# A change to a kernel

A Trainium2 kernel in raw Bass. Each change is traced through the code before it is run; then its result is given, and at the end why.

## The reference

~~~python
import numpy as np
import jax
import jax.numpy as jnp
def _softmax(x, axis=-1):
    return jax.nn.softmax(x, axis=axis)
def _gelu(x):
    return jax.nn.gelu(x, approximate=True)
def _silu(x):
    return jax.nn.silu(x)
def _sigmoid(x):
    return jax.nn.sigmoid(x)
def _layernorm(x, axis=-1, eps=1e-05):
    m = jnp.mean(x, axis=axis, keepdims=True)
    v = jnp.var(x, axis=axis, keepdims=True)
    return (x - m) / jnp.sqrt(v + eps)
def _scatter_add(tgt, idx, src, axis=0):
    return tgt.at[idx].add(src)
def _segment_sum(src, seg, n):
    return jax.ops.segment_sum(src, seg, n)
kernel_name = 'mk_rec_standalone_d1_rec_r8_047562'
def setup_inputs(seed: int=0):
    np.random.seed(seed)
    _w = jnp.asarray
    def _rec_inputs():
        import jax
        import jax.numpy as jnp
        _rk = jax.random.key(seed)
        r_x = -0.000521161 + 1.00038 * jax.random.normal(jax.random.fold_in(_rk, 1), (2048, 26, 32), jnp.float32)
        return r_x
    r_x = _rec_inputs()
    def _L0_rec_setup():
        import jax, jax.numpy as jnp
        import numpy as np
        FIELD_SIZE = 26
        EMBED_DIM = 32
        _I, _J = np.triu_indices(FIELD_SIZE, k=1)
        NUM_PAIRS = _I.shape[0]
        key = jax.random.key(seed)
        k1, k2, k3 = jax.random.split(key, 3)
        B = 512
        x = jax.random.normal(k1, (B, FIELD_SIZE, EMBED_DIM), dtype=jnp.float32)
        W = jax.random.normal(k2, (NUM_PAIRS, EMBED_DIM, EMBED_DIM), dtype=jnp.float32) * (1.0 / np.sqrt(EMBED_DIM))
        b = jax.random.normal(k3, (NUM_PAIRS, EMBED_DIM), dtype=jnp.float32) * 0.01
        return {'x': x, 'W': W, 'b': b}
    _L0_rec_all = _L0_rec_setup()
    _L0_rec_in = {k: v for k, v in _L0_rec_all.items() if k in ('W', 'b')}
    del _L0_rec_all
    return {'r_x': r_x, 'L0_rec_W': _L0_rec_in['W'], 'L0_rec_b': _L0_rec_in['b']}
def reference(r_x, L0_rec_W, L0_rec_b):
    import jax
    import jax.numpy as jnp
    def _L0_rec_ref(x, W, b):
        import jax, jax.numpy as jnp
        import numpy as np
        FIELD_SIZE = 26
        EMBED_DIM = 32
        _I, _J = np.triu_indices(FIELD_SIZE, k=1)
        NUM_PAIRS = _I.shape[0]
        i_idx = jnp.asarray(_I)
        j_idx = jnp.asarray(_J)
        v_i = x[:, i_idx, :]
        v_j = x[:, j_idx, :]
        t = jnp.einsum('bpd,ped->bpe', v_i, W) + b[None, :, :]
        return t * v_j
    y = _L0_rec_ref(r_x, L0_rec_W, L0_rec_b)
    return y
_drawn_inputs = setup_inputs
def setup_inputs(seed=0):
    import zlib
    import numpy as np
    out = dict(_drawn_inputs(seed))
    spreads = {}
    factors = {'L0_rec_b': 5.587}
    for name, (base, spread) in spreads.items():
        noise = np.random.default_rng([zlib.crc32(name.encode()), seed]).standard_normal(out[name].shape)
        drawn = base * np.exp(spread * noise) if base else spread * noise
        out[name] = jnp.asarray(drawn.astype(out[name].dtype))
    for name, factor in factors.items():
        out[name] = (out[name] * factor).astype(out[name].dtype)
    return out
~~~

## The kernel

This version passes the check below.

~~~python
import concourse.bass as bass
from concourse import mybir
from contextlib import ExitStack
def pairwise_bilinear_kernel(nc: bass.Bass, x: bass.AP, W: bass.AP, b: bass.AP, out: bass.AP):
    fp32 = mybir.dt.float32
    bf16 = mybir.dt.bfloat16
    ALU = mybir.AluOpType
    ACT = mybir.ActivationFunctionType
    P = 128
    BATCH, F, D = x.shape
    PAIRS = F * (F - 1) // 2
    TILES = BATCH // P
    COLS = PAIRS * D
    ROWG = P // D
    XG = (F + ROWG - 1) // ROWG
    BANK = 512
    SLOTS = 4
    def npairs(i):
        return F - 1 - i
    x_col = [min(g * P, F * D - P) for g in range(XG)]
    row_group = [(i * D - x_col[i // ROWG]) // D for i in range(F)]
    first_pair = [sum(npairs(k) for k in range(i)) for i in range(F)]
    w_first = [sum(npairs(k) for k in range(i) if row_group[k] == row_group[i]) for i in range(F)]
    W_BLOCKS = max(w_first[i] + npairs(i) for i in range(F))
    VEC, GPS, TRN = "v", "g", "t"
    UNITS = [((i,), GPS if i in (3, 7, 11, 15) else VEC) for i in range(18)]
    UNITS.insert(12, ((), TRN))
    UNITS += [((18, 22), GPS), ((19, 23), VEC), ((20,), VEC), ((21,), VEC), ((24,), VEC)]
    assert len(UNITS) % SLOTS == 0
    NU = len(UNITS)
    vec_upto = [sum(o == VEC for _, o in UNITS[:u + 1]) for u in range(NU)]
    gps_upto = [sum(o == GPS for _, o in UNITS[:u + 1]) for u in range(NU)]
    mm_upto = [sum(o != TRN for _, o in UNITS[:u + 1]) for u in range(NU)]
    NV, NG, NM = vec_upto[-1], gps_upto[-1], mm_upto[-1]
    TU = UNITS.index(((), TRN))
    CHUNKS = [(0, 4), (4, 8), (8, 14), (14, F - 1)]
    NC = len(CHUNKS)
    chunk_of = {i: c for c, (lo, hi) in enumerate(CHUNKS) for i in range(lo, hi)}
    def last_unit(c):
        return max(u for u, (fields, _) in enumerate(UNITS) if any(chunk_of[i] == c for i in fields))
    x_rows = x.rearrange("(t p) f d -> t p (f d)", p=P)
    out_rows = out.rearrange("(t p) c e -> t p (c e)", p=P)
    BR = 104
    assert COLS % BR == 0
    BC = COLS // BR
    b_flat = b.rearrange("c e -> (c e)")
    parts_dram = nc.dram_tensor("bias_parts", [3, COLS], bf16, kind="Internal").ap()
    ctx = ExitStack()
    with ctx:
        def sb(name, shape, dt):
            return ctx.enter_context(nc.sbuf_tensor(name, shape, dt))
        def sem(name):
            return ctx.enter_context(nc.semaphore(name))
        x_sb = [sb(f"x_sb{h}", [P, F * D], fp32) for h in range(2)]
        xT = [sb(f"xT{h}", [P, XG * P], fp32) for h in range(2)]
        out_sb = [sb(f"out_sb{h}", [P, COLS], fp32) for h in range(2)]
        t_sb = [sb(f"t_sb{n}", [P, 2 * BANK], fp32) for n in range(2)]
        W_sb = sb("W_sb", [P, W_BLOCKS * D], fp32)
        W_raw = sb("W_raw", [P, W_BLOCKS * D], fp32)
        bias_rows = sb("bias_rows", [P, COLS], bf16)
        ones = sb("ones", [P, P], bf16)
        ident = sb("ident", [P, P], fp32)
        b_sb = sb("b_sb", [BR, BC], fp32)
        b_rest = sb("b_rest", [BR, BC], fp32)
        b_parts = sb("b_parts", [BR, 3, BC], bf16)
        slot = [ctx.enter_context(nc.psum_tensor(f"slot{s}", [P, 2 * BANK], fp32)) for s in range(SLOTS)]
        x_in = [sem(f"x_in{h}") for h in range(2)]
        w_in = sem("w_in")
        w_turned = sem("w_turned")
        b_in = sem("b_in")
        b_split = sem("b_split")
        parts_out = sem("parts_out")
        bias_in = sem("bias_in")
        ones_set = sem("ones_set")
        ident_set = sem("ident_set")
        x_turned = sem("x_turned")
        xT_ready = sem("xT_ready")
        mm_done = sem("mm_done")
        vec_done = sem("vec_done")
        act_done = sem("act_done")
        gps_done = sem("gps_done")
        stored = [[sem(f"stored{h}_{c}") for c in range(NC)] for h in range(2)]
        block = ctx.enter_context(nc.Block())
        def later(n):
            return not isinstance(n, int) or n > 0
        def over_tiles(eng, tile_steps):
            for h in range(2):
                tile_steps(h, 0, h, True)
            with eng.Fori(1, TILES // 2 - 1) as k:
                for h in range(2):
                    tile_steps(k * 2 + h, k, h, True)
            for h in range(2):
                tile_steps(TILES - 2 + h, TILES // 2 - 1, h, h == 0)
        @block.sync
        def _(sp):
            sp.dma_start(b_sb[:, :], b_flat.rearrange("(r c) -> r c", r=BR)).then_inc(b_in, 16)
            for h in range(2):
                sp.dma_start(x_sb[h][:, :], x_rows[h, :, :]).then_inc(x_in[h], 16)
            sp.wait_ge(b_split, 4)
            sp.dma_start(parts_dram.rearrange("k (r c) -> r k c", r=BR), b_parts[:, :, :]).then_inc(parts_out, 16)
            sp.wait_ge(parts_out, 16)
            for q in range(ROWG):
                sp.dma_start(bias_rows[D * q:D * q + 3, :], parts_dram[:, :]).then_inc(bias_in, 16)
            def store(k, h):
                t = 2 * k + h
                ends = [last_unit(c) for c in range(NC)]
                steps = [(t * P * COLS + first_pair[lo] * D, t * NV + vec_upto[u], t * NG + gps_upto[u])
                         for (lo, _), u in zip(CHUNKS, ends)]
                if not isinstance(k, int):
                    for at, vec, gps in steps:
                        for value in (at * 4, vec, gps):
                            sp.compute_val(value)
                for c, (lo, hi) in enumerate(CHUNKS):
                    a, z = first_pair[lo] * D, first_pair[hi] * D
                    at, vec, gps = steps[c]
                    sp.wait_ge(vec_done, vec)
                    sp.wait_ge(gps_done, gps)
                    sp.dma_start(bass.AP(out.tensor, at, [[COLS, P], [1, z - a]]),
                                 out_sb[h][:, a:z]).then_inc(stored[h][c], 16)
            def next_load(t, h):
                sp.dma_start(x_sb[h][:, :], x_rows[t + 2, :, :]).then_inc(x_in[h], 16)
            for h in range(2):
                store(0, h)
                next_load(h, h)
            with sp.Fori(1, TILES // 2 - 1) as k:
                for h in range(2):
                    store(k, h)
                    next_load(k * 2 + h, h)
            for h in range(2):
                store(TILES // 2 - 1, h)
            for h in range(2):
                for c in range(NC):
                    sp.wait_ge(stored[h][c], 16 * (TILES // 2))
        @block.gpsimd
        def _(pool):
            nc.gpsimd.memset(ident[:, :], 0.0).then_inc(ident_set, 1)
            pool.wait_ge(ident_set, 1)
            nc.gpsimd.affine_select(out=ident[:, :], in_=ident[:, :], compare_op=ALU.not_equal, fill=1.0,
                                    base=0, pattern=[[-1, P]], channel_multiplier=1).then_inc(ident_set, 1)
            def tile_steps(t, k, h, more):
                pool.wait_ge(x_in[h], k * 16 + 16)
                if later(k):
                    for c in range(NC):
                        pool.wait_ge(stored[h][c], k * 16)
                for u, (fields, owner) in enumerate(UNITS):
                    if owner != GPS:
                        continue
                    n = gps_upto[u] - 1
                    pool.wait_ge(act_done, t * NG + gps_upto[u])
                    at = 0
                    for i in fields:
                        w = npairs(i) * D
                        a = first_pair[i] * D
                        last = nc.gpsimd.tensor_tensor(out_sb[h][:, a:a + w], t_sb[(h * NG + n) % 2][:, at:at + w],
                                                       x_sb[h][:, (i + 1) * D:F * D], ALU.mult)
                        at += w
                    last.then_inc(gps_done, 1)
            over_tiles(pool, tile_steps)
        @block.scalar
        def _(act):
            for i in range(F - 1):
                q, a, n = row_group[i], w_first[i] * D, npairs(i)
                p0 = first_pair[i]
                act.dma_start(W_raw[D * q:D * q + D, a:a + n * D].rearrange("e (c d) -> e c d", d=D),
                              W[p0:p0 + n, :, :].rearrange("c e d -> e c d")).then_inc(w_in, 16)
            def turn_out(h, tile):
                act.wait_ge(x_turned, tile + 1)
                nc.scalar.activation(xT[h][:, :], slot[TU % SLOTS][:, 0:XG * P], ACT.Copy).then_inc(xT_ready, 1)
            turn_out(0, 0)
            def tile_steps(t, k, h, more):
                for u, (fields, owner) in enumerate(UNITS):
                    if owner == TRN and more:
                        turn_out(1 - h, t + 1)
                    if owner == GPS:
                        n = gps_upto[u] - 1
                        w = sum(npairs(i) for i in fields) * D
                        act.wait_ge(mm_done, t * NM + mm_upto[u])
                        if later(t) or n >= 2:
                            act.wait_ge(gps_done, t * NG + n - 1)
                        nc.scalar.activation(t_sb[(h * NG + n) % 2][:, 0:w], slot[u % SLOTS][:, 0:w],
                                             ACT.Copy).then_inc(act_done, 1)
            over_tiles(act, tile_steps)
        @block.vector
        def _(dve):
            nc.vector.memset(ones[:, :], 1.0).then_inc(ones_set, 1)
            dve.wait_ge(b_in, 16)
            nc.vector.tensor_copy(b_parts[:, 0, :], b_sb[:, :]).then_inc(b_split, 1)
            dve.wait_ge(b_split, 1)
            nc.vector.tensor_tensor(b_rest[:, :], b_sb[:, :], b_parts[:, 0, :], ALU.subtract).then_inc(b_split, 1)
            dve.wait_ge(b_split, 2)
            nc.vector.tensor_copy(b_parts[:, 1, :], b_rest[:, :]).then_inc(b_split, 1)
            dve.wait_ge(b_split, 3)
            nc.vector.tensor_tensor(b_parts[:, 2, :], b_rest[:, :], b_parts[:, 1, :], ALU.subtract).then_inc(b_split, 1)
            dve.wait_ge(w_in, 16 * (F - 1))
            for q in range(ROWG):
                n = max(w_first[i] + npairs(i) for i in range(F - 1) if row_group[i] == q) * D
                rows = slice(D * q, D * q + D)
                nc.vector.transpose(W_sb[rows, 0:n], W_raw[rows, 0:n]).then_inc(w_turned, 1)
            def tile_steps(t, k, h, more):
                dve.wait_ge(x_in[h], k * 16 + 16)
                free = set()
                for u, (fields, owner) in enumerate(UNITS):
                    if owner != VEC:
                        continue
                    dve.wait_ge(mm_done, t * NM + mm_upto[u])
                    at = 0
                    for i in fields:
                        if later(k) and chunk_of[i] not in free:
                            free.add(chunk_of[i])
                            dve.wait_ge(stored[h][chunk_of[i]], k * 16)
                        w = npairs(i) * D
                        a = first_pair[i] * D
                        last = nc.vector.tensor_tensor(out_sb[h][:, a:a + w], slot[u % SLOTS][:, at:at + w],
                                                       x_sb[h][:, (i + 1) * D:F * D], ALU.mult)
                        at += w
                    last.then_inc(vec_done, 1)
            over_tiles(dve, tile_steps)
        @block.tensor
        def _(pe):
            def turn_x(s, h):
                for g in range(XG):
                    last = nc.tensor.transpose(slot[s][:, g * P:(g + 1) * P], x_sb[h][:, x_col[g]:x_col[g] + P],
                                               ident[:, :])
                last.then_inc(x_turned, 1)
            pe.wait_ge(ident_set, 2)
            pe.wait_ge(x_in[0], 16)
            turn_x(TU % SLOTS, 0)
            pe.wait_ge(ones_set, 1)
            pe.wait_ge(w_turned, ROWG)
            pe.wait_ge(bias_in, 16 * ROWG)
            def tile_steps(t, k, h, more):
                pe.wait_ge(xT_ready, t + 1)
                for u, (fields, owner) in enumerate(UNITS):
                    v = (u - SLOTS) % NU
                    tv = t if u >= SLOTS else t - 1
                    if u >= SLOTS or later(t):
                        if UNITS[v][1] == VEC:
                            pe.wait_ge(vec_done, tv * NV + vec_upto[v])
                        elif UNITS[v][1] == GPS:
                            pe.wait_ge(act_done, tv * NG + gps_upto[v])
                        elif more:
                            pe.wait_ge(xT_ready, tv + 2)
                    if owner == TRN:
                        if more:
                            pe.wait_ge(x_in[1 - h], k * 16 + 16 + 16 * h)
                            turn_x(u % SLOTS, 1 - h)
                        continue
                    at = 0
                    for i in fields:
                        q = row_group[i]
                        rows = slice(D * q, D * q + D)
                        bias = slice(D * q, D * q + 3)
                        done = 0
                        w = npairs(i) * D
                        while done < w:
                            m = min(w - done, BANK - at % BANK)
                            ps = slot[u % SLOTS][:, at:at + m]
                            a = first_pair[i] * D + done
                            nc.tensor.matmul(ps, ones[bias, :], bias_rows[bias, a:a + m], start=True, stop=False)
                            a = w_first[i] * D + done
                            g = i // ROWG
                            last = nc.tensor.matmul(ps, xT[h][rows, g * P:(g + 1) * P], W_sb[rows, a:a + m],
                                                    start=False, stop=True)
                            done += m
                            at += m
                    last.then_inc(mm_done, 1)
            over_tiles(pe, tile_steps)
_INS = ['r_x', 'L0_rec_W', 'L0_rec_b']
def kernel(**inputs):
    import numpy as _np
    import concourse.bacc as _bacc
    from concourse import mybir as _mybir
    from concourse.bass_utils import run_bass_kernel_spmd as _run
    nc = _bacc.Bacc("TRN2", target_bir_lowering=False, num_devices=1)
    arrays, args = {}, []
    for name in _INS:
        a = _np.ascontiguousarray(inputs[name])
        arrays[f"in_{name}_dram"] = a
        args.append(nc.dram_tensor(f"in_{name}_dram", a.shape, _mybir.dt.from_np(a.dtype), kind="ExternalInput").ap())
    batch, _, dim = inputs['r_x'].shape
    shape = (batch, inputs['L0_rec_W'].shape[0], dim)
    out = nc.dram_tensor("out_0_dram", shape, _mybir.dt.float32, kind="ExternalOutput").ap()
    pairwise_bilinear_kernel(nc, *args, out)
    r = _run(nc, [arrays], core_ids=[0])
    return r.results[0]["out_0_dram"]
~~~

## The check

Each version is built for the chip and then run in the instruction-level simulator with its race detector on. The run must end, and the outputs must be finite and agree with the reference within bounds. A version can fail by a data race, a semaphore race, a deadlock, NaN or inf, wrong values, a read of memory that it has not written, or a refusal by the build. The simulator fills memory that was never written with NaN and refuses most reads of bytes that still belong to an earlier tile. The race detector takes semaphore waits and drains, with what follows from them, as order. Queue order serves between TensorE's matmuls and transposes, except in the row-tile case below; on another engine it does not order a compute instruction's write after an earlier compute instruction's read, whatever the distance. It also counts as data races, when nothing orders them, two engines on one PSUM bank and 32-partition quadrant, reads included; two matmuls from different row tiles of one tiling mode into one bank and quadrant; and two Pool instructions in which different Q7 cores both read or both write the same 16 partitions, the cores being counted from each operand's start partition. A wait on an engine's compute instruction covers its earlier compute instructions. Most reads of SBUF or PSUM bytes last written under another tensor's name are refused, padding included.

## Change 1, to the kernel above

~~~diff
--- before.py
+++ after.py
@@ -3,6 +3,7 @@
 from contextlib import ExitStack
 def pairwise_bilinear_kernel(nc: bass.Bass, x: bass.AP, W: bass.AP, b: bass.AP, out: bass.AP):
     fp32 = mybir.dt.float32
+    fp32r = mybir.dt.float32r
     bf16 = mybir.dt.bfloat16
     ALU = mybir.AluOpType
     ACT = mybir.ActivationFunctionType
@@ -11,39 +12,60 @@
     PAIRS = F * (F - 1) // 2
     TILES = BATCH // P
     COLS = PAIRS * D
-    ROWG = P // D
-    XG = (F + ROWG - 1) // ROWG
     BANK = 512
     SLOTS = 4
-    def npairs(i):
-        return F - 1 - i
-    x_col = [min(g * P, F * D - P) for g in range(XG)]
-    row_group = [(i * D - x_col[i // ROWG]) // D for i in range(F)]
-    first_pair = [sum(npairs(k) for k in range(i)) for i in range(F)]
-    w_first = [sum(npairs(k) for k in range(i) if row_group[k] == row_group[i]) for i in range(F)]
-    W_BLOCKS = max(w_first[i] + npairs(i) for i in range(F))
-    VEC, GPS, TRN = "v", "g", "t"
-    UNITS = [((i,), GPS if i in (3, 7, 11, 15) else VEC) for i in range(18)]
-    UNITS.insert(12, ((), TRN))
-    UNITS += [((18, 22), GPS), ((19, 23), VEC), ((20,), VEC), ((21,), VEC), ((24,), VEC)]
-    assert len(UNITS) % SLOTS == 0
-    NU = len(UNITS)
-    vec_upto = [sum(o == VEC for _, o in UNITS[:u + 1]) for u in range(NU)]
-    gps_upto = [sum(o == GPS for _, o in UNITS[:u + 1]) for u in range(NU)]
-    mm_upto = [sum(o != TRN for _, o in UNITS[:u + 1]) for u in range(NU)]
-    NV, NG, NM = vec_upto[-1], gps_upto[-1], mm_upto[-1]
-    TU = UNITS.index(((), TRN))
-    CHUNKS = [(0, 4), (4, 8), (8, 14), (14, F - 1)]
+    PARTS = P // D
+    def pairs_of(lo, hi):
+        return sum(F - 1 - i for i in range(lo, hi))
+    first_pair = [pairs_of(0, i) for i in range(F)]
+    VEC, GPS = "v", "g"
+    UNITS = [(0, 1, VEC), (1, 2, VEC), (2, 3, VEC), (3, 4, GPS), (4, 5, VEC), (5, 6, VEC), (6, 7, VEC),
+             (7, 8, GPS), (8, 9, VEC), (9, 10, VEC), (10, 12, VEC), (12, 14, VEC), (14, 16, GPS),
+             (16, 18, VEC), (18, 21, GPS), (21, F - 1, GPS)]
+    assert all(pairs_of(lo, hi) * D <= 2 * BANK for lo, hi, _ in UNITS)
+    NG = sum(o == GPS for _, _, o in UNITS)
+    gps_upto = [sum(o == GPS for _, _, o in UNITS[:u + 1]) for u in range(len(UNITS))]
+    T_COLS = max(pairs_of(lo, hi) * D for lo, hi, o in UNITS if o == GPS)
+    PIECES = [(0, 7), (7, 13), (13, 19), (19, F - 1)]
+    assert all((hi - lo) * P <= 2 * BANK for lo, hi in PIECES)
+    W_CHUNKS = [(0, 4), (4, 10), (10, F - 1)]
+    assert all(pairs_of(lo, hi) <= P for lo, hi in W_CHUNKS)
+    EG = 2 * BANK // P
+    W_STEPS = D // EG
+    CHUNKS = [(0, 2), (2, 4), (4, 8), (8, 14), (14, 18), (18, F - 1)]
     NC = len(CHUNKS)
     chunk_of = {i: c for c, (lo, hi) in enumerate(CHUNKS) for i in range(lo, hi)}
-    def last_unit(c):
-        return max(u for u, (fields, _) in enumerate(UNITS) if any(chunk_of[i] == c for i in fields))
+    AHEAD = 3
+    LOAD_AT = 1
+    def items(text):
+        return [(w[0], int(w[1:])) if w != "-" else None for w in text.split()]
+    FIRST = items("X0 W0 W1 W2 W3 M0 M1 W4 M2 W5 M3 W6 W7 X1 M4 M5 W8 M6 W9 M7 W10 M8 W11 X2 "
+                  "M9 X3 M10 T0 M11 M12 T1 M13 T2 M14 T3 M15")
+    REST = items("M0 M1 M2 M3 M4 M5 M6 M7 M8 T0 M9 M10 T1 M11 M12 T2 M13 M14 T3 M15")
+    LAST = [item if item[0] == "M" else None for item in REST]
+    assert len(FIRST) % SLOTS == 0 and len(REST) % SLOTS == 0
+    def by_vec(item):
+        return item is not None and (UNITS[item[1]][2] == VEC if item[0] == "M" else item[0] == "W" and item[1] % 2 == 0)
+    def by_act(item):
+        return item is not None and not by_vec(item)
+    def is_split(item):
+        return item is not None and item[0] != "M"
+    def is_item(item):
+        return item is not None
+    def same(n, value):
+        return isinstance(n, int) and n == value
+    def list_of(t):
+        return FIRST if same(t, 0) else (LAST if same(t, TILES - 1) else REST)
+    def before(t, kind):
+        return 0 if same(t, 0) else sum(map(kind, FIRST)) + (t - 1) * sum(map(kind, REST))
+    def upto(t, kind, n):
+        if n < 0:
+            prev = FIRST if same(t, 1) else REST
+            return before(t, kind) - sum(map(kind, prev[len(prev) + n + 1:]))
+        return before(t, kind) + sum(map(kind, list_of(t)[:n + 1]))
     x_rows = x.rearrange("(t p) f d -> t p (f d)", p=P)
-    out_rows = out.rearrange("(t p) c e -> t p (c e)", p=P)
     BR = 104
     assert COLS % BR == 0
-    BC = COLS // BR
-    b_flat = b.rearrange("c e -> (c e)")
     parts_dram = nc.dram_tensor("bias_parts", [3, COLS], bf16, kind="Internal").ap()
     ctx = ExitStack()
     with ctx:
@@ -51,83 +73,99 @@
             return ctx.enter_context(nc.sbuf_tensor(name, shape, dt))
         def sem(name):
             return ctx.enter_context(nc.semaphore(name))
-        x_sb = [sb(f"x_sb{h}", [P, F * D], fp32) for h in range(2)]
-        xT = [sb(f"xT{h}", [P, XG * P], fp32) for h in range(2)]
+        x_sb = [sb(f"x_sb{h}", [P, F, D], fp32) for h in range(2)]
+        x_parts = sb("x_parts", [P, F - 1, PARTS, D], fp32r)
+        x_stack = [sb(f"x_stack{h}", [P, (F - 1) * P], fp32r) for h in range(2)]
+        W_parts = [sb(f"W_parts{n}", [P, EG, PARTS, D], fp32r) for n in range(2)]
+        W_stack = sb("W_stack", [P, COLS], fp32r)
+        bias_rows = sb("bias_rows", [P, COLS], bf16)
         out_sb = [sb(f"out_sb{h}", [P, COLS], fp32) for h in range(2)]
-        t_sb = [sb(f"t_sb{n}", [P, 2 * BANK], fp32) for n in range(2)]
-        W_sb = sb("W_sb", [P, W_BLOCKS * D], fp32)
-        W_raw = sb("W_raw", [P, W_BLOCKS * D], fp32)
-        bias_rows = sb("bias_rows", [P, COLS], bf16)
+        t_sb = [sb(f"t_sb{n}", [P, T_COLS], fp32) for n in range(2)]
         ones = sb("ones", [P, P], bf16)
         ident = sb("ident", [P, P], fp32)
-        b_sb = sb("b_sb", [BR, BC], fp32)
-        b_rest = sb("b_rest", [BR, BC], fp32)
-        b_parts = sb("b_parts", [BR, 3, BC], bf16)
+        ident_r = sb("ident_r", [P, P], fp32r)
+        b_sb = sb("b_sb", [BR, COLS // BR], fp32)
+        b_rest = sb("b_rest", [BR, COLS // BR], fp32)
+        b_parts = sb("b_parts", [BR, 3, COLS // BR], bf16)
         slot = [ctx.enter_context(nc.psum_tensor(f"slot{s}", [P, 2 * BANK], fp32)) for s in range(SLOTS)]
+        W_raw = [out_sb[1][:, c * D * D:(c + 1) * D * D].rearrange("p (e d) -> p e d", d=D)
+                 for c in range(len(W_CHUNKS))]
         x_in = [sem(f"x_in{h}") for h in range(2)]
-        w_in = sem("w_in")
-        w_turned = sem("w_turned")
+        w_in = [sem(f"w_in{c}") for c in range(len(W_CHUNKS))]
         b_in = sem("b_in")
         b_split = sem("b_split")
         parts_out = sem("parts_out")
+        bias_zero = sem("bias_zero")
         bias_in = sem("bias_in")
         ones_set = sem("ones_set")
         ident_set = sem("ident_set")
-        x_turned = sem("x_turned")
-        xT_ready = sem("xT_ready")
-        mm_done = sem("mm_done")
+        high_done = sem("high_done")
+        low_done = sem("low_done")
+        filled = sem("filled")
         vec_done = sem("vec_done")
         act_done = sem("act_done")
         gps_done = sem("gps_done")
         stored = [[sem(f"stored{h}_{c}") for c in range(NC)] for h in range(2)]
         block = ctx.enter_context(nc.Block())
-        def later(n):
-            return not isinstance(n, int) or n > 0
         def over_tiles(eng, tile_steps):
             for h in range(2):
-                tile_steps(h, 0, h, True)
+                tile_steps(h, 0, h)
             with eng.Fori(1, TILES // 2 - 1) as k:
                 for h in range(2):
-                    tile_steps(k * 2 + h, k, h, True)
+                    tile_steps(k * 2 + h, k, h)
             for h in range(2):
-                tile_steps(TILES - 2 + h, TILES // 2 - 1, h, h == 0)
+                tile_steps(TILES - 2 + h, TILES // 2 - 1, h)
+        def split_views(item, h):
+            kind, n = item
+            if kind == "W":
+                c, g = divmod(n, W_STEPS)
+                np = pairs_of(*W_CHUNKS[c])
+                src = W_raw[c][0:np, g * EG:(g + 1) * EG, :]
+                parts = W_parts[n % 2][0:np, :, :, :]
+                high, low = parts[:, :, 0::2, :], parts[:, :, 1::2, :]
+            else:
+                lo, hi = PIECES[n]
+                src = x_sb[h if kind == "X" else 1 - h][:, lo:hi, :]
+                parts = x_parts[:, lo:hi, :, :]
+                high, low = parts[:, :, 0:2, :], parts[:, :, 2:4, :]
+            rows, m, _ = src.shape
+            return src.unsqueeze(2).to_broadcast([rows, m, 2, D]), high, low
+        def empty_views(item, s, h):
+            kind, n = item
+            if kind == "W":
+                c, g = divmod(n, W_STEPS)
+                p0, np = first_pair[W_CHUNKS[c][0]], pairs_of(*W_CHUNKS[c])
+                src = slot[s][:, :].rearrange("k (e p) -> k p e", p=P)[:, 0:np, :]
+                dst = W_stack[:, p0 * D:(p0 + np) * D].rearrange("k (p e) -> k p e", e=D)
+                return src, dst[:, :, g * EG:(g + 1) * EG]
+            lo, hi = PIECES[n]
+            return slot[s][:, 0:(hi - lo) * P], x_stack[h if kind == "X" else 1 - h][:, lo * P:hi * P]
         @block.sync
         def _(sp):
-            sp.dma_start(b_sb[:, :], b_flat.rearrange("(r c) -> r c", r=BR)).then_inc(b_in, 16)
-            for h in range(2):
-                sp.dma_start(x_sb[h][:, :], x_rows[h, :, :]).then_inc(x_in[h], 16)
-            sp.wait_ge(b_split, 4)
-            sp.dma_start(parts_dram.rearrange("k (r c) -> r k c", r=BR), b_parts[:, :, :]).then_inc(parts_out, 16)
-            sp.wait_ge(parts_out, 16)
-            for q in range(ROWG):
-                sp.dma_start(bias_rows[D * q:D * q + 3, :], parts_dram[:, :]).then_inc(bias_in, 16)
-            def store(k, h):
-                t = 2 * k + h
-                ends = [last_unit(c) for c in range(NC)]
-                steps = [(t * P * COLS + first_pair[lo] * D, t * NV + vec_upto[u], t * NG + gps_upto[u])
-                         for (lo, _), u in zip(CHUNKS, ends)]
-                if not isinstance(k, int):
+            sp.dma_start(x_sb[0][:, :, :].rearrange("p f d -> p (f d)"), x_rows[0, :, :]).then_inc(x_in[0], 16)
+            for c, (lo, hi) in enumerate(W_CHUNKS):
+                np = pairs_of(lo, hi)
+                sp.dma_start(W_raw[c][0:np, :, :], W[first_pair[lo]:first_pair[lo] + np, :, :]).then_inc(w_in[c], 16)
+            sp.dma_start(x_sb[1][:, :, :].rearrange("p f d -> p (f d)"), x_rows[1, :, :]).then_inc(x_in[1], 16)
+            def store(t, k, h):
+                steps = []
+                for lo, hi in CHUNKS:
+                    units = [u for u, (a, _, _) in enumerate(UNITS) if lo <= a < hi]
+                    n = list_of(t).index(("M", units[-1]))
+                    steps.append((t * P * COLS + first_pair[lo] * D, upto(t, by_vec, n), t * NG + gps_upto[units[-1]]))
+                if not isinstance(t, int):
                     for at, vec, gps in steps:
                         for value in (at * 4, vec, gps):
                             sp.compute_val(value)
                 for c, (lo, hi) in enumerate(CHUNKS):
+                    at, vec, gps = steps[c]
                     a, z = first_pair[lo] * D, first_pair[hi] * D
-                    at, vec, gps = steps[c]
                     sp.wait_ge(vec_done, vec)
-                    sp.wait_ge(gps_done, gps)
+                    if not same(gps, 0):
+                        sp.wait_ge(gps_done, gps)
                     sp.dma_start(bass.AP(out.tensor, at, [[COLS, P], [1, z - a]]),
                                  out_sb[h][:, a:z]).then_inc(stored[h][c], 16)
-            def next_load(t, h):
-                sp.dma_start(x_sb[h][:, :], x_rows[t + 2, :, :]).then_inc(x_in[h], 16)
-            for h in range(2):
-                store(0, h)
-                next_load(h, h)
-            with sp.Fori(1, TILES // 2 - 1) as k:
-                for h in range(2):
-                    store(k, h)
-                    next_load(k * 2 + h, h)
-            for h in range(2):
-                store(TILES // 2 - 1, h)
+            over_tiles(sp, store)
             for h in range(2):
                 for c in range(NC):
                     sp.wait_ge(stored[h][c], 16 * (TILES // 2))
@@ -137,133 +175,215 @@
             pool.wait_ge(ident_set, 1)
             nc.gpsimd.affine_select(out=ident[:, :], in_=ident[:, :], compare_op=ALU.not_equal, fill=1.0,
                                     base=0, pattern=[[-1, P]], channel_multiplier=1).then_inc(ident_set, 1)
-            def tile_steps(t, k, h, more):
+            nc.gpsimd.memset(bias_rows[:, :].bitcast(fp32), 0.0).then_inc(bias_zero, 1)
+            nc.gpsimd.memset(ones[:, :], 0.0).then_inc(ones_set, 1)
+            pool.wait_ge(ones_set, 1)
+            nc.gpsimd.memset(ones[0:3, :], 1.0).then_inc(ones_set, 1)
+            def tile_steps(t, k, h):
                 pool.wait_ge(x_in[h], k * 16 + 16)
-                if later(k):
-                    for c in range(NC):
-                        pool.wait_ge(stored[h][c], k * 16)
-                for u, (fields, owner) in enumerate(UNITS):
-                    if owner != GPS:
-                        continue
-                    n = gps_upto[u] - 1
-                    pool.wait_ge(act_done, t * NG + gps_upto[u])
+                freed = set()
+                for n, item in enumerate(list_of(t)):
+                    if item is None or item[0] != "M" or UNITS[item[1]][2] != GPS:
+                        continue
+                    lo, hi, _ = UNITS[item[1]]
+                    g = gps_upto[item[1]] - 1
+                    pool.wait_ge(act_done, upto(t, by_act, n))
                     at = 0
-                    for i in fields:
-                        w = npairs(i) * D
+                    for i in range(lo, hi):
+                        if not same(k, 0) and chunk_of[i] not in freed:
+                            freed.add(chunk_of[i])
+                            pool.wait_ge(stored[h][chunk_of[i]], k * 16)
+                        w = pairs_of(i, i + 1) * D
                         a = first_pair[i] * D
-                        last = nc.gpsimd.tensor_tensor(out_sb[h][:, a:a + w], t_sb[(h * NG + n) % 2][:, at:at + w],
-                                                       x_sb[h][:, (i + 1) * D:F * D], ALU.mult)
+                        last = nc.gpsimd.tensor_tensor(
+                            out_sb[h][:, a:a + w], t_sb[(h * NG + g) % 2][:, at:at + w],
+                            x_sb[h][:, i + 1:F, :].rearrange("p f d -> p (f d)"), ALU.mult)
                         at += w
                     last.then_inc(gps_done, 1)
             over_tiles(pool, tile_steps)
         @block.scalar
         def _(act):
-            for i in range(F - 1):
-                q, a, n = row_group[i], w_first[i] * D, npairs(i)
-                p0 = first_pair[i]
-                act.dma_start(W_raw[D * q:D * q + D, a:a + n * D].rearrange("e (c d) -> e c d", d=D),
-                              W[p0:p0 + n, :, :].rearrange("c e d -> e c d")).then_inc(w_in, 16)
-            def turn_out(h, tile):
-                act.wait_ge(x_turned, tile + 1)
-                nc.scalar.activation(xT[h][:, :], slot[TU % SLOTS][:, 0:XG * P], ACT.Copy).then_inc(xT_ready, 1)
-            turn_out(0, 0)
-            def tile_steps(t, k, h, more):
-                for u, (fields, owner) in enumerate(UNITS):
-                    if owner == TRN and more:
-                        turn_out(1 - h, t + 1)
-                    if owner == GPS:
-                        n = gps_upto[u] - 1
-                        w = sum(npairs(i) for i in fields) * D
-                        act.wait_ge(mm_done, t * NM + mm_upto[u])
-                        if later(t) or n >= 2:
-                            act.wait_ge(gps_done, t * NG + n - 1)
-                        nc.scalar.activation(t_sb[(h * NG + n) % 2][:, 0:w], slot[u % SLOTS][:, 0:w],
-                                             ACT.Copy).then_inc(act_done, 1)
+            act.dma_start(b_sb[:, :], b.rearrange("c e -> (c e)").rearrange("(r c) -> r c", r=BR)).then_inc(b_in, 16)
+            def spread_bias():
+                act.wait_ge(b_split, 4)
+                act.dma_start(parts_dram.rearrange("k (r c) -> r k c", r=BR), b_parts[:, :, :]).then_inc(parts_out, 16)
+                act.wait_ge(parts_out, 16)
+                act.wait_ge(bias_zero, 1)
+                act.dma_start(bias_rows[0:3, :], parts_dram[:, :]).then_inc(bias_in, 16)
+            def high_parts(t, k, h, n):
+                item = list_of(t)[n]
+                kind, m = item
+                if kind == "W":
+                    c, g = divmod(m, W_STEPS)
+                    if g == 0:
+                        act.wait_ge(w_in[c], 16)
+                    if m >= 2:
+                        act.wait_ge(filled, upto(t, is_item, FIRST.index(("W", m - 2))))
+                elif kind == "X":
+                    if m == 0:
+                        act.wait_ge(x_in[h], 16)
+                else:
+                    if m == 0:
+                        act.wait_ge(x_in[1 - h], k * 16 + 16 + 16 * h)
+                        if not same(t, 0):
+                            act.wait_ge(filled, before(t, is_item))
+                    if same(t, 0):
+                        act.wait_ge(filled, upto(t, is_item, FIRST.index(("X", m))))
+                src, high, _ = split_views(item, h)
+                nc.scalar.activation(high, src, ACT.Copy).then_inc(high_done, 1)
+            def tile_steps(t, k, h):
+                todo = list_of(t)
+                if same(t, 0):
+                    for n in range(AHEAD):
+                        if is_split(todo[n]):
+                            high_parts(t, k, h, n)
+                for n, item in enumerate(todo):
+                    if n == LOAD_AT and not same(t, 0) and not same(t, TILES - 1):
+                        act.wait_ge(vec_done, before(t, by_vec))
+                        act.wait_ge(gps_done, t * NG)
+                        act.dma_start(x_sb[1 - h][:, :, :].rearrange("p f d -> p (f d)"),
+                                      x_rows[t + 1, :, :]).then_inc(x_in[1 - h], 16)
+                    if n + AHEAD < len(todo) and is_split(todo[n + AHEAD]):
+                        high_parts(t, k, h, n + AHEAD)
+                    if not by_act(item):
+                        continue
+                    s = n % SLOTS
+                    act.wait_ge(filled, upto(t, is_item, n))
+                    if item[0] != "M":
+                        src, dst = empty_views(item, s, h)
+                    else:
+                        lo, hi, _ = UNITS[item[1]]
+                        g = gps_upto[item[1]] - 1
+                        if not same(t, 0) or g >= 2:
+                            act.wait_ge(gps_done, t * NG + g - 1)
+                        w = pairs_of(lo, hi) * D
+                        src, dst = slot[s][:, 0:w], t_sb[(h * NG + g) % 2][:, 0:w]
+                    nc.scalar.activation(dst, src, ACT.Copy).then_inc(act_done, 1)
             over_tiles(act, tile_steps)
         @block.vector
         def _(dve):
-            nc.vector.memset(ones[:, :], 1.0).then_inc(ones_set, 1)
-            dve.wait_ge(b_in, 16)
-            nc.vector.tensor_copy(b_parts[:, 0, :], b_sb[:, :]).then_inc(b_split, 1)
-            dve.wait_ge(b_split, 1)
-            nc.vector.tensor_tensor(b_rest[:, :], b_sb[:, :], b_parts[:, 0, :], ALU.subtract).then_inc(b_split, 1)
-            dve.wait_ge(b_split, 2)
-            nc.vector.tensor_copy(b_parts[:, 1, :], b_rest[:, :]).then_inc(b_split, 1)
-            dve.wait_ge(b_split, 3)
-            nc.vector.tensor_tensor(b_parts[:, 2, :], b_rest[:, :], b_parts[:, 1, :], ALU.subtract).then_inc(b_split, 1)
-            dve.wait_ge(w_in, 16 * (F - 1))
-            for q in range(ROWG):
-                n = max(w_first[i] + npairs(i) for i in range(F - 1) if row_group[i] == q) * D
-                rows = slice(D * q, D * q + D)
-                nc.vector.transpose(W_sb[rows, 0:n], W_raw[rows, 0:n]).then_inc(w_turned, 1)
-            def tile_steps(t, k, h, more):
+            dve.wait_ge(ident_set, 2)
+            nc.vector.tensor_copy(ident_r[:, :], ident[:, :]).then_inc(ident_set, 1)
+            def split_bias():
+                dve.wait_ge(b_in, 16)
+                nc.vector.tensor_copy(b_parts[:, 0, :], b_sb[:, :]).then_inc(b_split, 1)
+                dve.wait_ge(b_split, 1)
+                nc.vector.tensor_tensor(b_rest[:, :], b_sb[:, :], b_parts[:, 0, :], ALU.subtract).then_inc(b_split, 1)
+                dve.wait_ge(b_split, 2)
+                nc.vector.tensor_copy(b_parts[:, 1, :], b_rest[:, :]).then_inc(b_split, 1)
+                dve.wait_ge(b_split, 3)
+                nc.vector.tensor_tensor(b_parts[:, 2, :], b_rest[:, :], b_parts[:, 1, :], ALU.subtract)\
+                    .then_inc(b_split, 1)
+            def low_parts(t, k, h, n):
+                item = list_of(t)[n]
+                dve.wait_ge(high_done, upto(t, is_split, n))
+                src, high, low = split_views(item, h)
+                nc.vector.tensor_tensor(low, src, high.bitcast(fp32), ALU.subtract).then_inc(low_done, 1)
+            def tile_steps(t, k, h):
+                todo = list_of(t)
+                if same(t, 0):
+                    for n in range(AHEAD - 1):
+                        if is_split(todo[n]):
+                            low_parts(t, k, h, n)
+                        if n == 0:
+                            split_bias()
                 dve.wait_ge(x_in[h], k * 16 + 16)
-                free = set()
-                for u, (fields, owner) in enumerate(UNITS):
-                    if owner != VEC:
-                        continue
-                    dve.wait_ge(mm_done, t * NM + mm_upto[u])
+                freed = set()
+                for n, item in enumerate(todo):
+                    if n + AHEAD - 1 < len(todo) and is_split(todo[n + AHEAD - 1]):
+                        low_parts(t, k, h, n + AHEAD - 1)
+                    if not by_vec(item):
+                        continue
+                    s = n % SLOTS
+                    dve.wait_ge(filled, upto(t, is_item, n))
+                    if item[0] != "M":
+                        src, dst = empty_views(item, s, h)
+                        nc.vector.tensor_copy(dst, src).then_inc(vec_done, 1)
+                        continue
+                    lo, hi, _ = UNITS[item[1]]
                     at = 0
-                    for i in fields:
-                        if later(k) and chunk_of[i] not in free:
-                            free.add(chunk_of[i])
+                    for i in range(lo, hi):
+                        if not same(k, 0) and chunk_of[i] not in freed:
+                            freed.add(chunk_of[i])
                             dve.wait_ge(stored[h][chunk_of[i]], k * 16)
-                        w = npairs(i) * D
+                        w = pairs_of(i, i + 1) * D
                         a = first_pair[i] * D
-                        last = nc.vector.tensor_tensor(out_sb[h][:, a:a + w], slot[u % SLOTS][:, at:at + w],
-                                                       x_sb[h][:, (i + 1) * D:F * D], ALU.mult)
+                        last = nc.vector.tensor_tensor(
+                            out_sb[h][:, a:a + w], slot[s][:, at:at + w],
+                            x_sb[h][:, i + 1:F, :].rearrange("p f d -> p (f d)"), ALU.mult)
                         at += w
                     last.then_inc(vec_done, 1)
             over_tiles(dve, tile_steps)
         @block.tensor
         def _(pe):
-            def turn_x(s, h):
-                for g in range(XG):
-                    last = nc.tensor.transpose(slot[s][:, g * P:(g + 1) * P], x_sb[h][:, x_col[g]:x_col[g] + P],
-                                               ident[:, :])
-                last.then_inc(x_turned, 1)
-            pe.wait_ge(ident_set, 2)
-            pe.wait_ge(x_in[0], 16)
-            turn_x(TU % SLOTS, 0)
-            pe.wait_ge(ones_set, 1)
-            pe.wait_ge(w_turned, ROWG)
-            pe.wait_ge(bias_in, 16 * ROWG)
-            def tile_steps(t, k, h, more):
-                pe.wait_ge(xT_ready, t + 1)
-                for u, (fields, owner) in enumerate(UNITS):
-                    v = (u - SLOTS) % NU
-                    tv = t if u >= SLOTS else t - 1
-                    if u >= SLOTS or later(t):
-                        if UNITS[v][1] == VEC:
-                            pe.wait_ge(vec_done, tv * NV + vec_upto[v])
-                        elif UNITS[v][1] == GPS:
-                            pe.wait_ge(act_done, tv * NG + gps_upto[v])
-                        elif more:
-                            pe.wait_ge(xT_ready, tv + 2)
-                    if owner == TRN:
-                        if more:
-                            pe.wait_ge(x_in[1 - h], k * 16 + 16 + 16 * h)
-                            turn_x(u % SLOTS, 1 - h)
-                        continue
-                    at = 0
-                    for i in fields:
-                        q = row_group[i]
-                        rows = slice(D * q, D * q + D)
-                        bias = slice(D * q, D * q + 3)
-                        done = 0
-                        w = npairs(i) * D
-                        while done < w:
-                            m = min(w - done, BANK - at % BANK)
-                            ps = slot[u % SLOTS][:, at:at + m]
-                            a = first_pair[i] * D + done
-                            nc.tensor.matmul(ps, ones[bias, :], bias_rows[bias, a:a + m], start=True, stop=False)
-                            a = w_first[i] * D + done
-                            g = i // ROWG
-                            last = nc.tensor.matmul(ps, xT[h][rows, g * P:(g + 1) * P], W_sb[rows, a:a + m],
-                                                    start=False, stop=True)
-                            done += m
-                            at += m
-                    last.then_inc(mm_done, 1)
+            pe.wait_ge(ident_set, 3)
+            def slot_free(t, n):
+                v = n - SLOTS
+                while v >= 0 and list_of(t)[v] is None:
+                    v -= SLOTS
+                if v < 0 and same(t, 0):
+                    return
+                prev = list_of(t)[v] if v >= 0 else (FIRST if same(t, 1) else REST)[v]
+                if by_vec(prev):
+                    pe.wait_ge(vec_done, upto(t, by_vec, v))
+                else:
+                    pe.wait_ge(act_done, upto(t, by_act, v))
+            def turn(item, s, h):
+                kind, m = item
+                if kind == "W":
+                    np = pairs_of(*W_CHUNKS[m // W_STEPS])
+                    blocks = [W_parts[m % 2][0:np, e, :, :] for e in range(EG)]
+                else:
+                    blocks = [x_parts[:, i, :, :] for i in range(*PIECES[m])]
+                for n, parts in enumerate(blocks):
+                    parts = parts.rearrange("p r d -> p (r d)")
+                    last = nc.tensor.matmul(slot[s][:, n * P:(n + 1) * P], parts, ident_r[0:parts.shape[0], :],
+                                            start=True, stop=True)
+                last.then_inc(filled, 1)
+            def products(u, s, h):
+                lo, hi, _ = UNITS[u]
+                a0, w = first_pair[lo] * D, pairs_of(lo, hi) * D
+                for bank in range(0, w, BANK):
+                    end = min(bank + BANK, w)
+                    nc.tensor.matmul(slot[s][:, bank:end], ones[:, :], bias_rows[:, a0 + bank:a0 + end],
+                                     start=True, stop=False)
+                    for i in range(lo, hi):
+                        a = max(first_pair[i] * D - a0, bank)
+                        z = min(first_pair[i + 1] * D - a0, end)
+                        if a < z:
+                            last = nc.tensor.matmul(slot[s][:, a:z], x_stack[h][:, i * P:(i + 1) * P],
+                                                    W_stack[:, a0 + a:a0 + z], start=False, stop=(z == end))
+                last.then_inc(filled, 1)
+            def tile_steps(t, k, h):
+                todo = list_of(t)
+                turned = set()
+                for n, item in enumerate(todo):
+                    if item is None:
+                        continue
+                    slot_free(t, n)
+                    if item[0] != "M":
+                        pe.wait_ge(low_done, upto(t, is_split, n))
+                        turn(item, n % SLOTS, h)
+                        continue
+                    lo, hi, _ = UNITS[item[1]]
+                    for p, (a, z) in enumerate(PIECES):
+                        if a < hi and lo < z and p not in turned:
+                            turned.add(p)
+                            if same(t, 0):
+                                pe.wait_ge(act_done, upto(0, by_act, FIRST.index(("X", p))))
+                            else:
+                                prev = FIRST if same(t, 1) else REST
+                                pe.wait_ge(act_done, upto(t, by_act, prev.index(("T", p)) - len(prev)))
+                    if same(t, 0):
+                        for c, (a, z) in enumerate(W_CHUNKS):
+                            if lo == a:
+                                done = FIRST.index(("W", (c + 1) * W_STEPS - 1))
+                                pe.wait_ge(vec_done, upto(0, by_vec, done))
+                                pe.wait_ge(act_done, upto(0, by_act, done))
+                        if item[1] == 0:
+                            pe.wait_ge(ones_set, 2)
+                            pe.wait_ge(bias_in, 16)
+                    products(item[1], n % SLOTS, h)
             over_tiles(pe, tile_steps)
 _INS = ['r_x', 'L0_rec_W', 'L0_rec_b']
 def kernel(**inputs):
~~~

### Trace

1. Hunks in order.
- Names: `fp32r` is added; the row-group tables go. New tables are `UNITS`, `PIECES`, `W_CHUNKS`, six `CHUNKS`, the schedules `FIRST`, `REST`, `LAST`, and the counters `before` and `upto`.
- Buffers: `x_parts`, `x_stack`, `W_parts`, `W_stack`, `ident_r` are new. `W_raw` becomes three views of `out_sb[1]`. `t_sb` shrinks.
- Semaphores: `w_in` becomes a list; `bias_zero`, `high_done`, `low_done`, `filled` are new; `w_turned`, `x_turned`, `xT_ready`, `mm_done` go.
- sync: loads of x and W, then the stores. The bias traffic and the next-tile load leave it.
- gpsimd: zeroing of `bias_rows`, setting of `ones`, chunked store waits.
- scalar: load of `b_sb`, a function `spread_bias`, high parts, slot emptying, next-tile load.
- vector: `ident_r`, bias split, low parts, slot emptying, products.
- tensor: transposes by matmul against `ident_r`, and stacked 128-row products.

2. Space, bytes per partition: x_sb 6656, x_parts 12800, x_stack 25600, W_parts 8192, W_stack 41600, bias_rows 20800, out_sb 83200, t_sb 2 x 704 x 4 = 5632, ones 256, the two identities 1024, b_sb, b_rest and b_parts 1400. The sum is 207160. The Trainium skill's SBUF page gives about 208 KiB usable. It fits by about 5,600. PSUM is four slots of two banks, 8 banks.

3. Table sizes. The widest unit is (10,12): 29 x 32 = 928 columns, at most 1024. W chunks hold 94, 111 and 120 pairs, each at most 128, 325 in total. `EG` = 8 and `W_STEPS` = 4, so W0 to W11, all listed. `FIRST` has 36 items (4 X, 12 W, 16 M, 4 T) and `REST` has 20; both divide by 4, so slots keep their phase between tiles. W4 to W7 sit at 7, 9, 11, 12, before M4 at 14; W11 at 22 precedes M10 at 26; X1 at 13 precedes M7 at 19; X2 at 23 precedes M11 at 28; X3 at 25 precedes M14 at 33. The asserts hold.

4. Arithmetic. x rows of the stack are high, high, low, low; W rows are high, low, high, low. The 128-row contraction therefore gives all four cross products. For W, `parts` is [np, 128] against `ident_r[0:np, :]`, giving the transpose in columns 0 to np-1 of each 128 block and zeros after; `empty_views` takes `0:np` and puts it at column `p*D + e`. This matches `W[p, e, d]` summed over d. Both fp32r operands are produced by engine writes with an fp32r output, and the low part is taken from the stored high part, so the split is consistent.

5. Does tile 1 overwrite `W_raw` too early, since it lies in `out_sb[1]`? The readers are the ACT high and DVE low instructions of W0 to W11. PE waits `low_done` for W11 before filling it, and `low_parts` waits `high_done`. Any tile 1 product waits a later `filled`, or an `act_done` issued behind one. Closed by `pe.wait_ge(low_done, upto(t, is_split, n))`.

6. Does `W_parts[n % 2]` get rewritten under PE? For W2 ACT waits `filled` at W0's position, index 1, so value 2, after the matmuls that read W0's parts. The low write follows `high_done`. Closed.

7. Slot reuse. At n = 4 in tile 0, W3 uses slot 0, last used by X0; `by_vec(X0)` is false, so PE waits `act_done` 1. At n = 5, M0 uses slot 1, last held W0, emptied by DVE: `vec_done` 1. In tile 15, `LAST` has None at 9, 12, 15, 18, and `slot_free` steps back past them. At a middle tile, n = 0 gives v = -4, `REST[-4]` = M13, owned by VEC, and `upto` subtracts the items after it. These hold.

8. Now M0 in tile 0, the first product. It needs X0, which is `act_done` 1; W0 to W3, which are `vec_done` 2 (W0, W2) and `act_done` 3 (X0, W1, W3). Those are produced by items 0 to 4, none of which needs the bias. Then come `pe.wait_ge(ones_set, 2)`, met by the two Pool memsets of `ones`, and `pe.wait_ge(bias_in, 16)`.

9. Who increments `bias_in`? The only line is in `spread_bias`: `act.dma_start(bias_rows[0:3, :], parts_dram[:, :]).then_inc(bias_in, 16)`. The removed sync block had five-step code for this in straight line: wait `b_split` 4, write `parts_dram`, wait `parts_out`, load `bias_rows`. Now it is wrapped in a `def`. Where is it called?

10. The ACT block issues `act.dma_start(b_sb...)`, defines `spread_bias`, `high_parts` and `tile_steps`, and ends with `over_tiles(act, tile_steps)`. Inside `tile_steps` the calls are `high_parts(t, k, h, n)` for n = 0 to 2, the load at `LOAD_AT`, `high_parts(t, k, h, n + AHEAD)`, `empty_views`, and the copy. No `spread_bias()` appears. The vector counterpart is different: `if n == 0: split_bias()` is there, so `b_split` does reach 4, yet nobody waits for it.

11. Could another line bring `bias_in` to 16? The name occurs at its creation, in the uncalled body, and in PE's wait. `bias_zero` is incremented by Pool and waited only in the uncalled body. So `bias_in` stays 0.

12. Consequence by hand. PE fills X0, W0, W1, W2, W3, so `filled` reaches 5, and stops at M0. DVE stops at `dve.wait_ge(filled, 6)` for M0. ACT runs high parts ahead: W4's (m = 4) needs W2 filled, which is met, and W5's needs W3 filled at value 5, met. It then stops before W6's high parts, which wait for W4 to be filled. Pool waits `act_done` for M3; sync waits `vec_done` for its first store. Nothing can advance PE.

13. Does anything fail sooner? The work before the stall: `b_rest` and `b_parts` are chained by `b_split` 1, 2, 3; `ident_r` waits `ident_set` 2; `ones` rows 0 to 2 wait the full memset. DVE and ACT empty alternating W items into `W_stack` at different e groups of 8 columns, so the element sets are disjoint. Operands are SBUF or PSUM on PE, ACT and DVE only, Pool touches SBUF alone, and the views have at most three free dimensions. No earlier fault stands out.

14. Forecast: the certain fault is the uncalled `spread_bias`, which leaves `pe.wait_ge(bias_in, 16)` without any increment on every schedule. The run stops at the first product. A build refusal over an fp32r operand is the only small rival.

Verdict before the run: it deadlocks (chance of passing: 2 in 100).

### Result

The version deadlocked.

~~~text
DeadlockException: Deadlock detected!
simulate(): machine quiescent with 50 timeline(s) still parked — deadlock:
  core 0 I-1189: parked on SemWait { wait: SyncWait { sync_type: semaphore, id: 109, ant_name: Some("bias_in"), wait_mode: sem_ge_imm, wait_value: Some(16), wait_reg: None }, receive_overhead_ns: 29 }
  core 0 I-298: parked on SemWait { wait: SyncWait { sync_type: semaphore, id: 116, ant_name: Some("act_done"), wait_mode: sem_ge_imm, wait_value: Some(5), wait_reg: None }, receive_overhead_ns: 35 }
[cut]
~~~

## Trying a fix

Steps 9 to 11 found it: I-1189 is the tensor block's `bias_in` wait for 16, with `spread_bias` never called; I-298, `act_done` 5, is Pool's wait for M3. The message is cut. The call belongs after ACT's first high parts, since `split_bias` follows the low part of X0, which needs `high_done` 1.

~~~diff
--- before.py
+++ after.py
@@ -238,4 +238,5 @@
                         if is_split(todo[n]):
                             high_parts(t, k, h, n)
+                    spread_bias()
                 for n, item in enumerate(todo):
                     if n == LOAD_AT and not same(t, 0) and not same(t, TILES - 1):
~~~

The call runs once, in tile 0. Its waits need only the vector block's four `b_split` increments, Pool's `bias_zero` and its own DMA, none behind a later ACT instruction. `bias_in` then reaches 16 and M0 proceeds. No buffer or count changes. The later schedule, hand-traced through W11 and the T items, shows no cycle. The risk is a fault that the stall hid: the fp32r precision, a race, or the symbolic counts of the middle tiles. Chance of passing: 88 in 100.

The patched version passed the check.

The run confirms that the call was missing and that the rest holds in the simulator; the patched version was not run on a chip. It cures the fault: the bias rows are now loaded after the zeroing and before M0 reads them. ACT now waits for the bias store in tile 0 before it empties X0. The sync block, after the load of `x_sb[1]` and before its stores, is another place for the sequence.

## Why change 1 failed

The deciding rule comes from the code: a wait needs an increment that is issued, and a `def` whose body holds it issues nothing until it is called. Before the change, the bias sequence stood directly in the sync block and ran. A chip would hang too; the Trainium skill's page on debugging hangs lists unsatisfiable semaphore waits as a usual cause.

The trace in hindsight. The forecast was right. Steps 9 to 11 decided it, and step 12's stall recounts correctly.

One slip: step 9 says "five-step code", but it lists four steps, and the removed loop over `ROWG` issued four loads, so that sequence issued seven instructions: two waits, one store and four loads.

Step 14's doubt over a build refusal is settled: the version was built and simulated. That no other fault stood behind the stall is supported for the simulator by the patched version, which adds one call and changes nothing else. The chip was not run.

To carry over. When a change moves straight-line setup code into a local function or to another engine's block, find the call, and for each semaphore that is waited on find an increment that is really issued.
